# A change to a kernel

A Trainium2 kernel in raw Bass. Each change is traced through the code before it is run; then its result is given, and at the end why.

## The inputs

From the reference program:

~~~python
kernel_name = 'mk_gnn_preln_d1_gnn_r8_5a7bb6'
~~~

The reference program's inputs, by name, type and shape:

~~~text
x: float32 [12500, 16]
src: int32 [400000]
dst: int32 [400000]
edge_attr_8: float32 [400000, 8]
L0_gnn_edge_w: float32 [3, 8, 256]
L0_gnn_edge_b: float32 [3, 256]
L0_gnn_root_w: float32 [3, 16, 16]
L0_gnn_root_b: float32 [3, 16]
L0_gnn_bn_gamma: float32 [2, 16]
L0_gnn_bn_beta: float32 [2, 16]
L0_gnn_pred_w: float32 [16, 16]
L0_gnn_pred_b: float32 [16]
~~~

## The kernel

This version passes the check below. Parts that the changes do not touch are left out, as marked.

~~~python
from contextlib import ExitStack
import concourse.bass as bass
from concourse import mybir
P = 128
ALU = mybir.AluOpType
ACT = mybir.ActivationFunctionType
AX_X = mybir.AxisListType.X
F32 = mybir.dt.float32
F32R = mybir.dt.float32r
I16 = mybir.dt.int16
I32 = mybir.dt.int32
U8 = mybir.dt.uint8
TILES = 25
PICKED = 10
FETCHED = TILES - PICKED
FOLD = 4
FOLD_BITS = 2
BANKS = 4
SLOTS = 5
PAIR = 2
CUT = 13
ROUNDS = 4
QUAD = 4
PARTS = (slice(0, 5), slice(5, 10))
HALF = 5
KEYS = 3
TURNS = 3
BATCH = 3
BATCHES = 3
RESTS = {1: 2, 6: 0, 11: 1}
LEAD = (20, 10, 10)
TRIPLE = 3
WIN = 112
NODE_P = 125
ROOM = 4
SUB = 4
EPS = 1e-5
CREDIT = SLOTS
def gnn_kernel(nc, x, src, dst, edge_attr, edge_w, edge_b, root_w, root_b, gamma, beta, pred_w, pred_b, out):
    N, D = x.shape
    E, F = edge_attr.shape
    L = edge_w.shape[0]
    FD = F * D
    GE = P * TILES
    G = E // GE
    BODIES = G // SLOTS
    PER = N // NODE_P
    CHUNKS = PER // SUB
    CN = NODE_P * SUB
    WINDOWS = -(-N // WIN)
    assert E == G * GE and G == BODIES * SLOTS and FD == P and D * (F + 1) <= 512
    assert N == NODE_P * PER and PER == CHUNKS * SUB and CHUNKS % SLOTS == 0 and CN <= 512
    FINE = -(-N // (P * FOLD))
    SELW = FINE * D
    assert SELW <= 512
    table = nc.dram_tensor("node_table", [N, D], F32, kind="Internal").ap()
    keys = nc.dram_tensor("edge_keys", [G * PICKED, P], I16, kind="Internal").ap()
    def parts(a, tail=""):
        v = a.rearrange(f"(g e) {tail} -> g e {tail}", g=G)
        return [w.rearrange(f"g (p j) {tail} -> g p j {tail}", p=P)
                for w in (v[:, 0:P * FETCHED], v[:, P * FETCHED:GE])]
    src_f, src_p = parts(src)
    dst_f, dst_p = parts(dst)
    ea_f, ea_p = parts(edge_attr, "f")
    cols_f, cols_p = slice(0, FETCHED), slice(FETCHED, TILES)
    with ExitStack() as ctx:
        def sb(name, shape, dt=F32):
            return ctx.enter_context(nc.sbuf_tensor(name, shape, dt))
        def ps(name, shape):
            return ctx.enter_context(nc.psum_tensor(name, shape, F32))
        def sem(name):
            return ctx.enter_context(nc.semaphore(name))
        idx = [sb(f"idx{u}", [P, FETCHED], I32) for u in range(SLOTS)]
        ea = [sb(f"ea{u}", [P, TILES, F]) for u in range(SLOTS)]
        WIDTH = D + FD
        CUTS, WHOLES = CUT * WIDTH, (TILES - CUT) * WIDTH
        ROUND = CUTS // ROUNDS
        WHOLE, SPLIT = slice(0, TILES - CUT), slice(TILES - CUT, TILES)
        EARLY = BATCHES * BATCH
        LATE = slice(EARLY, TILES - CUT)
        assert EARLY <= WHOLE.stop <= FETCHED
        assert CUTS % ROUNDS == 0 and ROUND <= 512
        xbig = sb("xbig", [P, CUTS + PAIR * WHOLES])
        xs = xbig[:, 0:CUTS].rearrange("p (a b) -> p a b", b=WIDTH)
        row_room = sb("row_room", [P, max(WHOLES, PER * D)])
        rows = row_room[0:NODE_P, 0:PER * D].rearrange("p (m d) -> p m d", d=D)
        xw = [xbig[:, CUTS + i * WHOLES:CUTS + (i + 1) * WHOLES].rearrange("p (a b) -> p a b", b=WIDTH)
              for i in range(PAIR)]
        xw.append(row_room[:, 0:WHOLES].rearrange("p (a b) -> p a b", b=WIDTH))
        x_far = xbig[:, 0:CUTS + WHOLES].rearrange("p (a b) -> p a b", b=WIDTH)
        hot = [sb(f"hot{i}", [P, TILES, WIN], F32R) for i in range(PAIR)]
        cut_room = sb("cut_room", [P, max(CUTS, ROOM * SUB * NODE_P)])
        xcut = cut_room[:, 0:CUTS]
        xparts = sb("xparts", [P, 2, CUT, WIDTH], F32R)
# ... lines 95 to 105 left out
        NODES = FOLD * SELW
# ... lines 107 to 111 left out
        GP = G * PICKED
        USED = max(PER * D, NODES)
# ... lines 114 to 145 left out
        eps = sb("eps", [P, 1])
        z = sb("z", [WIN, D + FD])
        z_lower = sb("z_lower", [WIN, D + FD])
        zT = sb("zT", [P, QUAD, WIN])
        zxT = sb("zxT", [D, QUAD, WIN])
# ... lines 151 to 165 left out
        bn_t = sb("bn_t", [D, 1])
        bn_b = sb("bn_b", [D, 1])
        bn_diag = sb("bn_diag", [D, 2 * D])
        far_idx, far_ea, far_rel = (
            distance[i][:].rearrange("p a b -> p (a b)").bitcast(dt)[:, 0:n]
            for i, dt, n in ((0, I32, TILES), (1, F32, TILES * F), (2, F32, TILES)))
        far_ea = far_ea.rearrange("p (j f) -> p j f", f=F)
        far_col = sb("far_col", [P, 1])
        far_col_i = sb("far_col_i", [P, 1], I32)
        bank = [ps(f"bank{i}", [P, 512]) for i in range(8)]
        QUADS = -(-G // QUAD)
        assert QUAD * WIN <= 512
        p_z = bank[0][0:WIN, 0:D + FD]
        p_agg = bank[2][0:D, 0:QUAD * WIN].rearrange("d (q w) -> d q w", w=WIN)
        p_parts = bank[0][0:WIN, 0:2 * (D + FD)]
        Z_T = 2 * (D + FD)
        assert Z_T + 2 * WIN <= 512
        p_zT, p_zxT = bank[0][:, Z_T:Z_T + WIN], bank[0][0:D, Z_T + WIN:Z_T + 2 * WIN]
        p_cut = bank[1][:, 0:ROUND]
        p_sel = [bank[3 + i][:, 0:SELW] for i in range(BANKS)]
        p_t = [bank[i][0:NODE_P, 0:SUB * D].rearrange("p (m d) -> p m d", d=D) for i in range(TURNS)]
        WIDE = TILES * F
        assert PAIR * WIDE + WIN <= 512
        p_ea = [bank[7][:, i * WIDE:(i + 1) * WIDE].rearrange("p (j f) -> p j f", f=F) for i in range(PAIR)]
        p_col = bank[7][:, PAIR * WIDE:PAIR * WIDE + WIN]
        p_norm = bank[6][0:NODE_P, 0:2 * D]
        p_r = [bank[i][0:D, 0:CN].rearrange("d (m p) -> d m p", m=SUB) for i in range(TURNS, 2 * TURNS)]
        s_const = sem("const_loaded")
        s_dst = sem("dst_loaded")
        s_iota = sem("iota_done")
        s_v = sem("vector_step")
# ... lines 197 to 227 left out
        s_nodes = sem("nodes_split")
        s_dist = sem("distances_ready")
        s_low = sem("low_onehot_ready")
        s_pick = sem("tile_picked")
        s_taken = sem("pick_taken")
        s_mask = sem("masks_ready")
        s_xg = sem("picks_summed")
        s_xc = sem("rows_copied")
        s_ea = sem("features_in_psum")
        s_col = sem("columns_in_psum")
        s_hot = sem("onehot_ready")
        s_prod = sem("products_ready")
        s_early = sem("early_products_ready")
        s_batch = [[sem(f"batch{i}_gathered{u}") for u in range(SLOTS)] for i in range(BATCHES)]
        s_seg = sem("segments_summed")
        s_cut = sem("products_cut")
        s_upper = sem("upper_parts_set")
        s_round = sem("upper_round_in_psum")
        s_first_prod = sem("split_products_ready")
        s_lower = sem("lower_parts_set")
        s_zl = sem("lower_sums_copied")
        s_z = sem("sums_joined")
        s_T = sem("sums_transposed")
        s_zT = sem("transposed_copied")
        s_mm = sem("messages_ready")
        s_add = sem("messages_added")
        s_x = sem("x_loaded")
        s_out = sem("output_written")
        s_mark = sem("wait_passed")
        s_fgo = sem("far_group_begun")
        s_fload = sem("far_edges_loaded")
# ... lines 259 to 269 left out
        def chunk_of(c):
            return agg[:, 0:N].rearrange("d (p m) -> d m p", m=PER)[:, bass.ds(c * SUB, SUB), :]
        def run_of(c):
            return agg[:, c * CN:(c + 1) * CN].rearrange("d (m p) -> d m p", m=SUB)
        def bodies(eng):
            for b in range(BODIES):
                yield b, b == 0, b == BODIES - 1
        def node_chunks(eng, n0):
            for c in range(CHUNKS):
                yield c, c % SLOTS, n0 + c
        def quad_of(layer, g):
            return layer * QUADS + g // QUAD
        LATER = FETCHED - EARLY
        def batch_of(j, u):
            return s_batch[j // BATCH][u] if j < EARLY else s_gath[u]
        def land_first(eng, body, u, count):
            for i in range(BATCHES):
                some = min(BATCH, max(0, count - i * BATCH))
                if body * BATCH + some:
                    eng.wait_ge(s_batch[i][u], (body * BATCH + some) * 16)
            if body * LATER + max(0, count - EARLY):
                eng.wait_ge(s_gath[u], (body * LATER + max(0, count - EARLY)) * 16)
        def early_to(layer, g):
            return BATCHES * (sum(G - n for n in LEAD[:layer]) + max(0, g - LEAD[layer] + 1))
        def ends_quad(g):
            return g % QUAD == QUAD - 1 or g == G - 1
        def apart(eng):
            eng.sem_inc(s_mark, 1)
        FAR = WINDOWS - 1
        def farthest(eng):
            eng.wait_ge(s_flag, 1)
            return eng.value_load(far_i[0:1, 0:1], min_val=0, max_val=N)
        @block.sync
        def _(sp):
# ... lines 304 to 312 left out
            def write_table(layer):
                sp.wait_ge(s_rows, layer + 1)
                sp.dma_start(table.rearrange("(p m) d -> p m d", m=PER), rows).then_inc(s_table, 16)
                sp.wait_ge(s_table, layer * 16 + 16)
                sp.wait_ge(s_tail, layer + 1)
                whole = N // P
                by_block = table[0:whole * P, :].rearrange("(m p) d -> p m d", p=P)
                for k in range(FOLD):
                    count = len(range(k, whole, FOLD))
                    sp.dma_start(nodes_raw[:, k, 0:count, :], by_block[:, k::FOLD, :]).then_inc(s_nload, 16)
                sp.dma_start(nodes_raw[0:N - whole * P, whole % FOLD, whole // FOLD, :],
                             table[whole * P:N, :]).then_inc(s_nload, 16)
            def load_far(layer):
                with sp.Fori(0, G) as g:
                    n = layer * G + g
                    sp.wait_ge(s_fgo, n + 1)
                    for cols, of_src, of_ea in ((cols_f, src_f, ea_f), (cols_p, src_p, ea_p)):
                        sp.dma_start(far_idx[:, cols], of_src[bass.ds(g, 1), :, :]
                                     .rearrange("g p j -> (g p) j")).then_inc(s_fload, 16)
                        sp.dma_start(far_ea[:, cols, :], of_ea[bass.ds(g, 1), :, :, :]
                                     .rearrange("g p j f -> (g p) j f")).then_inc(s_fload, 16)
            def load_edges(layer, b, u):
                sp.wait_ge(s_prod, layer * G + b * SLOTS + (u + 1))
                early = early_to(layer, (b - 1) * SLOTS + u) if b else early_to(layer - 1, G - SLOTS + u) if layer else 0
                if early:
                    sp.wait_ge(s_early, early)
                g = bass.ds(b * SLOTS + u, 1)
                sp.dma_start(idx[u][:], src_f[g, :, :].rearrange("g p j -> (g p) j")).then_inc(s_idx[u], 16)
                sp.dma_start(ea[u][:, cols_f, :], ea_f[g, :, :, :]
                             .rearrange("g p j f -> (g p) j f")).then_inc(s_idx[u], 16)
                sp.dma_start(ea[u][:, cols_p, :], ea_p[g, :, :, :]
                             .rearrange("g p j f -> (g p) j f")).then_inc(s_idx[u], 16)
            def load_keys(layer, b, u):
                sp.wait_ge(s_keyd, 16)
                sp.wait_ge(s_low, (layer * G + b * SLOTS) * 2 + (2 * u + 2 * CREDIT - 2))
                sp.dma_start(
                    key[u % KEYS][:].rearrange("p t e -> p (t e)"),
                    keys[bass.ds((b * SLOTS + u) * PICKED, PICKED), :].rearrange("(a t) e -> a (t e)", a=1)
                    .to_broadcast([P, PICKED * P])).then_inc(s_key[u], 16)
            AHEAD = 2
            def load_others(layer):
                for u in range(AHEAD, SLOTS):
                    load_keys(layer, 0, u)
                for b in range(1, BODIES):
                    for u in range(SLOTS):
                        load_edges(layer, b, u)
                        load_keys(layer, b, u)
                far = farthest(sp)
                with sp.If(far > WIN - 1):
                    load_far(layer)
                sp.sem_inc(s_mark, 1)
# ... lines 364 to 383 left out
        def _(pool):
            pool.iota(col_i[:], [[1, P]], base=0, channel_multiplier=0).then_inc(s_iota, 1)
            pool.iota(row_i[:], [[0, 1]], base=0, channel_multiplier=1).then_inc(s_iota, 1)
            for k in range(FOLD):
                pool.iota(low_id_i[:, k:k + 1], [[0, 1]], base=k * P, channel_multiplier=1).then_inc(s_iota, 1)
            def gather_far(layer):
                with pool.Fori(0, G) as g:
                    pool.wait_ge(s_fload, (layer * G + g) * 64 + 64)
                    apart(pool)
                    for j in range(TILES):
                        pool.indirect_dma_start(
                            out=x_far[:, j, 0:D], out_offset=None, in_=table[:, :],
                            in_offset=bass.IndirectOffsetOnAxis(ap=far_idx[:, j:j + 1], axis=0),
                        ).then_inc(s_fgath, 16)
            def multiply(layer, g, i):
                if g >= LEAD[layer]:
                    k = layer * G + g
                    u = g % SLOTS
                    here = slice(i * BATCH, (i + 1) * BATCH)
                    pool.wait_ge(s_batch[i][u], (layer * BODIES + g // SLOTS + 1) * 16 * BATCH)
                    pool.wait_ge(s_seg, k + CREDIT - 2)
                    nc.gpsimd.tensor_tensor(
                        xw[k % TRIPLE][:, here, D:D + FD].rearrange("p j (f d) -> p j f d", d=D),
                        xg[u][:, here, :].unsqueeze(2).to_broadcast([P, BATCH, F, D]),
                        ea[u][:, here, :].unsqueeze(3).to_broadcast([P, BATCH, F, D]), ALU.mult).then_inc(s_early, 1)
            def gather(layer):
                pool.wait_ge(s_table, layer * 16 + 16)
                apart(pool)
                for b in range(BODIES):
                    for u in range(SLOTS):
                        pool.wait_ge(s_idx[u], (layer * BODIES + b) * 48 + 48)
                        pool.wait_ge(s_seg, layer * G + b * SLOTS + (u + 1))
                        apart(pool)
                        for j in range(FETCHED):
                            if j in RESTS:
                                multiply(layer, b * SLOTS + u - (RESTS[j] == BATCHES - 1), RESTS[j])
                                if b * SLOTS + u < LEAD[layer]:
                                    land_first(pool, layer * BODIES + b, u, j)
                            pool.indirect_dma_start(
                                out=xg[u][:, j, :], out_offset=None, in_=table[:, :],
                                in_offset=bass.IndirectOffsetOnAxis(ap=idx[u][:, j:j + 1], axis=0),
                            ).then_inc(batch_of(j, u), 16)
                multiply(layer, G - 1, BATCHES - 1)
                far = farthest(pool)
                with pool.If(far > WIN - 1):
                    gather_far(layer)
                pool.sem_inc(s_mark, 1)
            for layer in range(L):
                gather(layer)
        @block.vector
        def _(dve):
            steps = [0]
            def step(ins):
                steps[0] += 1
                ins.then_inc(s_v, 1)
                dve.wait_ge(s_v, steps[0])
            dve.sem_inc(s_dist, 1)
            for _ in range(2 * CREDIT):
                dve.sem_inc(s_low, 1)
            for _ in range(PICKED):
                dve.sem_inc(s_taken, 1)
            def clear_tail():
                nc.vector.memset(nodes_raw[:, :, N // (P * FOLD):FINE, :], 0.0).then_inc(s_tail, 1)
            for _ in range(CREDIT):
                dve.sem_inc(s_prod, 1)
                dve.sem_inc(s_add, 1)
                dve.sem_inc(s_node, 1)
# ... lines 451 to 500 left out
            def set_weights(layer):
                nc.vector.tensor_copy(w_now[:], w_all[:, bass.ds(layer, 1), :].rearrange("p l o -> p (l o)"))
                nc.vector.tensor_copy(eb_now[:], eb_all[:, bass.ds(layer, 1), :].rearrange("p l o -> p (l o)"))
                nc.vector.tensor_copy(rw_now[:], rw_all[:, bass.ds(layer, 1), :].rearrange("p l o -> p (l o)")
                                      ).then_inc(s_w, 1)
            def root_sums(layer):
                for c, u, n in node_chunks(dve, layer * 2 * CHUNKS):
                    dve.wait_ge(s_root, n + (1 + CREDIT))
                    nc.vector.tensor_scalar(run_of(c), p_r[u % TURNS], rb_all[:, bass.ds(layer, 1)], None,
                                            ALU.add).then_inc(s_node, 1)
                dve.wait_ge(s_node, (layer * 2 + 1) * CHUNKS + CREDIT)
                apart(dve)
            def segments_far(layer):
                with dve.Fori(0, G) as g:
# ... lines 515 to 519 left out
                    dve.wait_ge(s_fload, n * 64 + 64)
                    dve.wait_ge(s_fgath, n * (16 * TILES) + 16 * TILES)
                    products(x_far, x_far[:, :, 0:D], far_ea).then_inc(s_fprod, 1)
                    with dve.Fori(0, FAR) as w:
                        m = n * FAR + w
                        dve.wait_ge(s_fv, done + w * 3 + 1)
                        nc.vector.tensor_scalar(far_rel, far_rel, -float(WIN), None, ALU.add).then_inc(s_fv, 1)
                        nc.vector.tensor_scalar(far_col[:], far_col[:], float(WIN), float(N), ALU.add,
                                                ALU.min).then_inc(s_fv, 1)
                        dve.wait_ge(s_fv, done + w * 3 + 3)
                        onehots(hot[0], far_rel).then_inc(s_fhot, 1)
                        nc.vector.tensor_copy(far_col_i[:], far_col[:]).then_inc(s_fv, 1)
                        dve.wait_ge(s_fv, done + w * 3 + 4)
                        apart(dve)
                        base = dve.value_load(far_col_i[0:1, 0:1], min_val=0, max_val=N)
# ... lines 535 to 538 left out
                        apart(dve)
            def onehots(buf, rel):
                return nc.vector.tensor_tensor(
                    buf[:], p_col.unsqueeze(1).to_broadcast([P, TILES, WIN]),
                    rel.unsqueeze(2).to_broadcast([P, TILES, WIN]), ALU.is_equal)
            def products(buf, rows_of, features):
                tiles = buf.shape[1]
                xj = rows_of.unsqueeze(2).to_broadcast([P, tiles, F, D])
                ef = features.unsqueeze(3).to_broadcast([P, tiles, F, D])
                return nc.vector.tensor_tensor(
                    buf[:, :, D:D + FD].rearrange("p j (f d) -> p j f d", d=D), xj, ef, ALU.mult)
            def split_nodes(layer):
                dve.wait_ge(s_keyd, 16)
                dve.wait_ge(s_nload, (layer + 1) * (16 * (FOLD + 1)))
                nc.vector.tensor_scalar(nodes_cut.bitcast(I32), nodes_raw.bitcast(I32), -(1 << 12), None,
                                        ALU.bitwise_and).then_inc(s_split, 1)
                dve.wait_ge(s_split, layer + 1)
                upper, lower = (nodes[i][:].rearrange("p k d f -> p k f d") for i in (1, 0))
                nc.vector.tensor_copy(upper, nodes_cut)
                nc.vector.tensor_tensor(lower, nodes_raw, nodes_cut, ALU.subtract).then_inc(s_nodes, 1)
                dve.wait_ge(s_nodes, layer + 1)
            def compare_targets(layer, b, u):
                k = layer * G + b * SLOTS + u
                dve.wait_ge(s_seg, k + CREDIT - 1)
                rel = dst_rel[:, bass.ds(b * SLOTS + u, 1), :].rearrange("p g j -> p (g j)")
                onehots(hot[k % PAIR], rel).then_inc(s_hot, 1)
            def set_masks(layer, b, u):
                k = layer * G + b * SLOTS + u
                g = b * SLOTS + u
                dve.wait_ge(s_taken, k * PICKED)
                nc.vector.tensor_tensor(
                    mask[k % PAIR][:], p_col[:, 0:FINE].unsqueeze(1).to_broadcast([P, PICKED, FINE]),
                    fine[:, g * PICKED:(g + 1) * PICKED].unsqueeze(2).to_broadcast([P, PICKED, FINE]),
                    ALU.is_equal).then_inc(s_mask, 1)
            def take_picks(layer, b, u, half, lower_of=None):
# ... lines 574 to 577 left out
                for t in range(t0, t1):
                    dve.wait_ge(s_pick, k * PICKED + t + (1 + PICKED))
                    nc.vector.tensor_tensor(
                        spread[:, t - t0, :, :],
                        mask[k % PAIR][:, t, :].unsqueeze(1).to_broadcast([P, D, FINE]),
                        p_sel[t % BANKS].rearrange("p (d f) -> p d f", d=D), ALU.mult).then_inc(s_taken, 1)
                    if lower_of is not None and t < ROUNDS:
                        take_lower(lower_of, t)
                dve.wait_ge(s_taken, k * PICKED + (t1 + PICKED))
                nc.vector.tensor_reduce(xg[u % SLOTS][:, FETCHED + t0:FETCHED + t1, :],
                                        spread[:, 0:t1 - t0, :, :], AX_X, ALU.add).then_inc(s_xg, 1)
            def multiply_split(layer, b, u):
                k = layer * G + b * SLOTS + u
                body = layer * BODIES + b
                dve.wait_ge(s_ea, k + 1)
                dve.wait_ge(s_gath[u], (body + 1) * 16 * LATER)
                dve.wait_ge(s_xg, k * 2 + 2)
                if k:
                    dve.wait_ge(s_lower, ROUNDS * k)
                products(xs, xg[u][:, SPLIT, :], p_ea[k % PAIR][:, SPLIT, :]).then_inc(s_first_prod, 1)
            def multiply_whole(layer, b, u):
                k = layer * G + b * SLOTS + u
                body = layer * BODIES + b
                dve.wait_ge(s_gath[u], (body + 1) * 16 * LATER)
                dve.wait_ge(s_seg, k + CREDIT - 2)
                if b * SLOTS + u < LEAD[layer]:
                    for i in range(BATCHES):
                        dve.wait_ge(s_batch[i][u], (body + 1) * 16 * BATCH)
                    products(xw[k % TRIPLE], xg[u][:, WHOLE, :], p_ea[k % PAIR][:, WHOLE, :]).then_inc(s_prod, 1)
                else:
                    products(xw[k % TRIPLE][:, LATE, :], xg[u][:, LATE, :],
                             p_ea[k % PAIR][:, LATE, :]).then_inc(s_prod, 1)
            def cut_upper(k):
                dve.wait_ge(s_xc, 2 * k + 1)
                dve.wait_ge(s_first_prod, k + 1)
                if k:
                    dve.wait_ge(s_upper, k)
                nc.vector.tensor_scalar(xcut.bitcast(I32), xbig[:, 0:CUTS].bitcast(I32), -(1 << 12), None,
                                        ALU.bitwise_and).then_inc(s_cut, 1)
            def take_lower(k, r):
                here = slice(r * ROUND, (r + 1) * ROUND)
                lower = xparts[:, 1, :, :].rearrange("p a b -> p (a b)")
                dve.wait_ge(s_round, ROUNDS * k + r + 1)
                dve.wait_ge(s_seg, k + CREDIT)
                nc.vector.tensor_tensor(lower[:, here], xbig[:, here], p_cut, ALU.subtract).then_inc(s_lower, 1)
            def join(k):
                dve.wait_ge(s_zl, k + 1)
                nc.vector.tensor_tensor(z[:], z_lower[:], p_z, ALU.add).then_inc(s_z, 1)
            def add_quad(layer, g):
                group = range(g - g % QUAD, g + 1)
                bases = [dve.value_load(base_i[0:1, i:i + 1], min_val=0, max_val=N - 1) for i in group]
                dve.wait_ge(s_mm, quad_of(layer, g) + 1)
                for i, base in zip(group, bases):
                    here = agg[:, bass.ds(base, WIN)]
                    dve.wait_ge(s_add, layer * G + i + CREDIT)
                    nc.vector.tensor_tensor(here, here, p_agg[:, i % QUAD, :], ALU.add).then_inc(s_add, 1)
            def copy_features(layer, b, u):
                body = layer * BODIES + b + u // SLOTS
                k = layer * G + b * SLOTS + u
                u = u % SLOTS
                dve.wait_ge(s_idx[u], body * 48 + 48)
                dve.wait_ge(s_prod, k + CREDIT - 1)
                nc.vector.tensor_copy(p_ea[k % PAIR], ea[u][:]).then_inc(s_ea, 1)
            def segments(layer):
                copy_features(layer, 0, 0)
# ... lines 643 to 645 left out
                take_picks(layer, 0, 0, 1)
                for b, first, last in bodies(dve):
                    for u in range(SLOTS):
                        another = not (last and u == SLOTS - 1)
                        k = layer * G + b * SLOTS + u
                        multiply_split(layer, b, u)
# ... lines 652 to 668 left out
                add_quad(layer, G - 1)
                dve.wait_ge(s_add, layer * G + (G + CREDIT))
                apart(dve)
                far = farthest(dve)
# ... lines 673 to 681 left out
            BN_STEPS = 6
            for layer in range(L - 1):
                segments(layer)
                taken = [0]
                def link(ins):
                    taken[0] += 1
                    ins.then_inc(s_v, 1)
                    dve.wait_ge(s_v, layer * BN_STEPS + (steps[0] + taken[0]))
# ... lines 690 to 707 left out
                dve.wait_ge(s_norm, layer + 1)
                dve.wait_ge(s_node, (layer * 2 + 2) * CHUNKS + CREDIT)
                apart(dve)
                scale, shift = (p_norm[:, i * D:(i + 1) * D].unsqueeze(1).to_broadcast([NODE_P, PER, D])
# ... lines 712 to 722 left out
            for c, u, n in node_chunks(dve, (2 * L - 1) * CHUNKS):
                dve.wait_ge(s_root, n + (1 + CREDIT))
                nc.vector.tensor_tensor(rows[:, bass.ds(c * SUB, SUB), :], p_t[u % TURNS],
                                        x_nm[:, bass.ds(c * SUB, SUB), :], ALU.add).then_inc(s_node, 1)
            dve.wait_ge(s_node, 2 * L * CHUNKS + CREDIT)
            nc.vector.tensor_tensor(rows, rows, pb[:].unsqueeze(1).to_broadcast([NODE_P, PER, D]),
                                    ALU.add).then_inc(s_rows, 1)
        @block.scalar
        def _(act):
# ... lines 732 to 741 left out
                    c = cb * SLOTS + u
                    nc.scalar.activation(stage[u], rows[:, bass.ds(c * SUB, SUB), :], ACT.Copy).then_inc(s_stage, 1)
                for u in range(SLOTS):
                    c = cb * SLOTS + u
                    act.wait_ge(s_chT, cb * SLOTS + (u + 1))
                    nc.scalar.activation(chunk_of(c), p_r[u % TURNS], ACT.Copy).then_inc(s_first, 1)
            act.wait_ge(s_first, CHUNKS)
            def normed(number, function=ACT.Relu, chunk=run_of, **norm):
                for c, u, n in node_chunks(act, number * CHUNKS):
                    act.wait_ge(s_root, n + 1)
                    nc.scalar.activation(hT[u][:], chunk(c), function, **norm).then_inc(s_hT, 1)
            normed(0)
            def copy_lower(k):
                act.wait_ge(s_seg, k + (1 + CREDIT))
                nc.scalar.activation(z_lower[:], p_parts[:, D + FD:], ACT.Copy).then_inc(s_zl, 1)
            def copy_upper(k):
                act.wait_ge(s_cut, k + 1)
                nc.scalar.activation(xparts[:, 0, :, :].rearrange("p a b -> p (a b)"), xcut, ACT.Copy)
                for r in range(ROUNDS):
                    if k + r:
                        act.wait_ge(s_lower, ROUNDS * k + r)
                    last = nc.scalar.activation(p_cut, xcut[:, r * ROUND:(r + 1) * ROUND], ACT.Copy)
                    last.then_inc(s_round, 1)
                act.wait_ge(s_round, ROUNDS * k + ROUNDS)
                act.sem_inc(s_upper, 1)
            def copy_transposed(s_trans, count, s_copied, place=0):
                act.wait_ge(s_trans, count)
                nc.scalar.activation(zT[:, place, :], p_zT, ACT.Copy)
                nc.scalar.activation(zxT[:, place, :], p_zxT, ACT.Copy).then_inc(s_copied, 1)
            def copy_sums(layer, g):
                if g % QUAD == 0 and layer + g:
                    act.wait_ge(s_mm, quad_of(layer, g))
                copy_transposed(s_T, layer * G + g + 1, s_zT, g % QUAD)
            def copy_segments_far(layer):
                with act.Fori(0, G) as g:
                    with act.Fori(0, FAR) as w:
                        m = (layer * G + g) * FAR + w
                        act.wait_ge(s_fseg, m + 1)
                        nc.scalar.activation(z[:], p_z, ACT.Copy).then_inc(s_fz, 1)
                        copy_transposed(s_fT, m + 1, s_fzT)
            def compare_keys(layer, b, u, half):
                body = layer * BODIES + b + u // SLOTS
                k = layer * G + b * SLOTS + u
                u = u % SLOTS
                tiles = PARTS[half]
                act.wait_ge(s_key[u], body * 16 + 16)
                act.wait_ge(s_pick, k * PICKED + tiles.stop)
                before = k * (4 * FOLD) + half * 2 * FOLD
                act.wait_ge(s_dist, before + 1)
                for f in range(FOLD):
                    nc.scalar.activation(distance[f][:, 0:tiles.stop - tiles.start, :], key[u % KEYS][:, tiles, :], ACT.Abs,
                                         bias=low_id[:, f:f + 1]).then_inc(s_dist, 1)
                for f in range(FOLD):
                    act.wait_ge(s_dist, before + f + 2)
                    nc.scalar.activation(low_hot[:, f, tiles, :], distance[f][:, 0:tiles.stop - tiles.start, :], ACT.Relu,
                                                bias=one[:], scale=-1.0).then_inc(s_dist, 1)
                act.wait_ge(s_dist, before + 2 * FOLD + 1)
                act.sem_inc(s_low, 1)
            def copy_rows(layer, b, u):
                k = layer * G + b * SLOTS + u
                act.wait_ge(s_gath[u], (layer * BODIES + b + 1) * 16 * LATER)
                act.wait_ge(s_xg, k * 2 + 2)
                if k:
                    act.wait_ge(s_lower, ROUNDS * k)
                nc.scalar.activation(xs[:, :, 0:D], xg[u][:, SPLIT, :], ACT.Copy).then_inc(s_xc, 1)
            def copy_other_rows(layer, b, u):
                k = layer * G + b * SLOTS + u
                for i in range(BATCHES):
                    act.wait_ge(s_batch[i][u], (layer * BODIES + b + 1) * 16 * BATCH)
                act.wait_ge(s_gath[u], (layer * BODIES + b + 1) * 16 * LATER)
                act.wait_ge(s_seg, k + CREDIT - 2)
                nc.scalar.activation(xw[k % TRIPLE][:, :, 0:D], xg[u][:, WHOLE, :], ACT.Copy).then_inc(s_xc, 1)
            def copy_segments(layer):
                for u, half in ((0, 0), (0, 1), (1, 0), (1, 1)):
                    compare_keys(layer, 0, u, half)
                for b, first, last in bodies(act):
                    for u in range(SLOTS):
                        k = layer * G + b * SLOTS + u
                        copy_rows(layer, b, u)
                        if not (first and u == 0):
                            copy_lower(k - 1)
                        copy_other_rows(layer, b, u)
                        copy_upper(k)
                        if not (first and u == 0):
                            copy_sums(layer, b * SLOTS + u - 1)
                        if not (last and u >= SLOTS - 2):
                            compare_keys(layer, b, u + 2, 0)
                            compare_keys(layer, b, u + 2, 1)
                copy_lower(layer * G + (G - 1))
                copy_sums(layer, G - 1)
                far = farthest(act)
                with act.If(far > WIN - 1):
                    copy_segments_far(layer)
                act.sem_inc(s_mark, 1)
            for layer in range(L - 1):
                copy_segments(layer)
                for c, u, n in node_chunks(act, (layer * 2 + 1) * CHUNKS):
                    act.wait_ge(s_root, n + (1 + CREDIT))
                    nc.scalar.activation(rows[:, bass.ds(c * SUB, SUB), :], p_t[u % TURNS], ACT.Copy).then_inc(s_node, 1)
                act.wait_ge(s_var, layer + 2)
# ... lines 842 to 846 left out
            normed(2 * L - 1, chunk=chunk_of)
        @block.tensor
        def _(pe):
            for _ in range(PICKED):
                pe.sem_inc(s_pick, 1)
            for _ in range(CREDIT):
                pe.sem_inc(s_root, 1)
                pe.sem_inc(s_seg, 1)
            pe.wait_ge(s_ident, 1)
            pe.wait_ge(s_keyf, 1)
            flat = key_f.rearrange("p g j -> p (g j)")
            for c in range(PICKED):
                if c >= 2:
                    pe.wait_ge(s_key16, c - 1)
                nc.tensor.transpose(bank[c % 2][0:G, 0:P], flat[:, c * G:(c + 1) * G], ident[:]).then_inc(s_keyT, 1)
            def find_bases():
                pe.wait_ge(s_key16, PICKED)
                pe.wait_ge(s_base, 1)
                nc.tensor.transpose(bank[0][0:G, 0:P], low_p[:], ident[:]).then_inc(s_baseT, 1)
                pe.wait_ge(s_base, 2)
                nc.tensor.matmul(bank[1][:, 0:G], ones[0:G, :], low_d[:], start=True, stop=True).then_inc(s_baseT, 1)
                pe.wait_ge(s_base, 3)
                nc.tensor.transpose(bank[0][0:1, 0:P], far_p[:], ident[:]).then_inc(s_baseT, 1)
            for cb in range(CHUNKS // SLOTS):
                if cb == CHUNKS // SLOTS - 2:
                    find_bases()
                for u in range(SLOTS):
                    pe.wait_ge(s_stage, cb * SLOTS + (u + 1))
                    if u >= TURNS:
                        pe.wait_ge(s_first, cb * SLOTS + (u - TURNS + 1))
                    for m in range(SUB):
                        last = nc.tensor.transpose(p_r[u % TURNS][:, m, :], stage[u][:, m, :],
                                                   ident[0:NODE_P, 0:NODE_P])
                    last.then_inc(s_chT, 1)
            pe.wait_ge(s_first, CHUNKS)
            def root_products(layer):
                pe.wait_ge(s_w, layer + 1)
                apart(pe)
                for c, u, n in node_chunks(pe, layer * 2 * CHUNKS):
                    pe.wait_ge(s_hT, layer * CHUNKS + c + 1)
                    pe.wait_ge(s_node, n + (CREDIT - 1))
                    apart(pe)
                    nc.tensor.matmul(p_r[u % TURNS], rw_now[:], hT[u][:], start=True, stop=True).then_inc(s_root, 1)
            root_products(0)
            def sum_tiles(wholes, onehots):
                first, last = SPLIT.start, TILES - 1
                for j in (*range(first, last), *range(first), last):
                    ends = dict(start=j == first, stop=j == last)
                    if j >= first:
                        done = nc.tensor.matmul(p_parts, onehots[:, j, :],
                                                xparts[:, :, j - first, :], **ends)
                    else:
                        nc.tensor.matmul(p_z, onehots[:, j, :].bitcast(F32), wholes[:, j, :], **ends)
                return done
            def sum_tiles_far(products, onehots):
                for j in range(TILES):
                    last = nc.tensor.matmul(p_z, onehots[:, j, :].bitcast(F32), products[:, j, :],
                                            start=j == 0, stop=j == TILES - 1)
                return last
            def transpose_sums():
                nc.tensor.transpose(p_zT, z[:, D:D + FD], ident[0:WIN, 0:WIN])
                return nc.tensor.transpose(p_zxT, z[:, 0:D], ident[0:WIN, 0:WIN])
            def messages(count=1):
                to = p_agg[:, 0:count, :].rearrange("d q w -> d (q w)")
                nc.tensor.matmul(to, w_now[:], zT[:, 0:count, :].rearrange("p q w -> p (q w)"), start=True, stop=False)
                return nc.tensor.matmul(to, eb_now[:], zxT[:, 0:count, :].rearrange("d q w -> d (q w)"),
                                        start=False, stop=True)
            def segment_sums_far(layer):
                with pe.Fori(0, G) as g:
                    pe.wait_ge(s_fprod, layer * G + g + 1)
                    apart(pe)
                    with pe.Fori(0, FAR) as w:
                        m = (layer * G + g) * FAR + w
                        pe.wait_ge(s_fhot, m + 1)
                        sum_tiles_far(x_far, hot[0]).then_inc(s_fseg, 1)
                        pe.wait_ge(s_fz, m + 1)
                        transpose_sums().then_inc(s_fT, 1)
                        pe.wait_ge(s_fzT, m + 1)
                        messages().then_inc(s_fmm, 1)
            def pick(layer, b, u, t):
                k = layer * G + b * SLOTS + u
                for half, tiles in enumerate(PARTS):
                    if t == tiles.start:
                        pe.wait_ge(s_low, k * 2 + (half + 1 + 2 * CREDIT))
                before = t - BANKS if t >= BANKS else max(range(t, PICKED, BANKS)) - PICKED
                pe.wait_ge(s_taken, k * PICKED + (before + 1 + PICKED))
                for f in range(FOLD):
                    for i in (1, 0):
                        last = nc.tensor.matmul(
                            p_sel[t % BANKS], low_hot[:, f, t, :],
                            nodes[i][:, f, :, :].rearrange("p d f -> p (d f)"),
                            start=(f, i) == (0, 1), stop=(f, i) == (FOLD - 1, 0))
                last.then_inc(s_pick, 1)
            def transposes_of(k):
                pe.wait_ge(s_z, k + 1)
                transpose_sums().then_inc(s_T, 1)
            def messages_of(layer, g):
                count = g % QUAD + 1
                pe.wait_ge(s_zT, layer * G + g + 1)
                pe.wait_ge(s_add, layer * G + g - count + 1 + CREDIT)
                messages(count).then_inc(s_mm, 1)
            def segment_sums(layer):
                pe.wait_ge(s_nodes, layer + 1)
                apart(pe)
                pe.wait_ge(s_node, (layer * 2 + 1) * CHUNKS + CREDIT)
                apart(pe)
                for t in range(PICKED):
                    pick(layer, 0, 0, t)
                for b, first, last in bodies(pe):
                    for u in range(SLOTS):
                        k = layer * G + b * SLOTS + u
                        for t in range(PICKED):
                            if not (last and u == SLOTS - 1):
                                pick(layer, b, u + 1, t)
                            if t == 4 and not (first and u == 0):
                                transposes_of(k - 1)
                            if t == 7 and not (first and u == 0) and ends_quad(b * SLOTS + u - 1):
                                messages_of(layer, b * SLOTS + u - 1)
                        pe.wait_ge(s_hot, k + 1)
                        pe.wait_ge(s_xc, 2 * k + 2)
                        pe.wait_ge(s_prod, k + (1 + CREDIT))
                        if b * SLOTS + u >= LEAD[layer]:
                            pe.wait_ge(s_early, early_to(layer, b * SLOTS + u))
                        pe.wait_ge(s_upper, k + 1)
                        pe.wait_ge(s_lower, ROUNDS * k + ROUNDS)
                        if k:
                            pe.wait_ge(s_zT, k)
                        sum_tiles(xw[k % TRIPLE], hot[k % PAIR]).then_inc(s_seg, 1)
                transposes_of(layer * G + (G - 1))
                messages_of(layer, G - 1)
                far = farthest(pe)
                with pe.If(far > WIN - 1):
                    segment_sums_far(layer)
                pe.sem_inc(s_mark, 1)
            for layer in range(L - 1):
                segment_sums(layer)
                pe.wait_ge(s_sum, layer + 1)
                for c, u, n in node_chunks(pe, (layer * 2 + 1) * CHUNKS):
                    pe.wait_ge(s_node, n + (CREDIT - 1))
                    apart(pe)
                    for m in range(SUB):
                        last = nc.tensor.transpose(p_t[u % TURNS][:, m, :], chunk_of(c)[:, m, :], ident[0:D, 0:D])
                    last.then_inc(s_root, 1)
                pe.wait_ge(s_diag, layer + 1)
                apart(pe)
                nc.tensor.matmul(p_norm, ones[0:D, 0:NODE_P], bn_diag[:], start=True, stop=True).then_inc(s_norm, 1)
                root_products(layer + 1)
            segment_sums(L - 1)
            for c, u, n in node_chunks(pe, (2 * L - 1) * CHUNKS):
                pe.wait_ge(s_hT, L * CHUNKS + c + 1)
                pe.wait_ge(s_node, n + (CREDIT - 1))
                apart(pe)
                for m in range(SUB):
                    last = nc.tensor.matmul(p_t[u % TURNS][:, m, :], hT[u][:, m, :], pw[:], start=True, stop=True)
                last.then_inc(s_root, 1)
def kernel(**inputs):
    import numpy as _np
# ... lines 1004 to 1012 left out
    }
    nc = _bacc.Bacc("TRN2", target_bir_lowering=False, num_devices=1)
    arrays, args = {}, []
    for name, a in laid.items():
        a = _np.ascontiguousarray(a)
        arrays[f"in_{name}"] = a
        args.append(nc.dram_tensor(f"in_{name}", a.shape, _mybir.dt.from_np(a.dtype), kind="ExternalInput").ap())
    o = nc.dram_tensor("out_x", w["x"].shape, _mybir.dt.float32, kind="ExternalOutput").ap()
    gnn_kernel(nc, *args, o)
    r = _run(nc, [arrays], core_ids=[0])
    return r.results[0]["out_x"]
~~~

## The check

Each version is built for the chip and then run in the instruction-level simulator with its race detector on. The run must end, and the outputs must be finite and agree with the reference within bounds. A version can fail by a data race, a semaphore race, a deadlock, NaN or inf, wrong values, a read of memory that it has not written, or a refusal by the build. The simulator fills memory that was never written with NaN and refuses most reads of bytes that still belong to an earlier tile. The race detector takes semaphore waits and drains, with what follows from them, as order. Queue order serves between TensorE's matmuls and transposes, except in the row-tile case below; on another engine it does not order a compute instruction's write after an earlier compute instruction's read, whatever the distance. It also counts as data races, when nothing orders them, two engines on one PSUM bank and 32-partition quadrant, reads included; two matmuls from different row tiles of one tiling mode into one bank and quadrant; and two Pool instructions in which different Q7 cores both read or both write the same 16 partitions, the cores being counted from each operand's start partition. A wait on an engine's compute instruction covers its earlier compute instructions. Most reads of SBUF or PSUM bytes last written under another tensor's name are refused, padding included.

## Change 1, to the kernel above

~~~diff
--- before.py
+++ after.py
@@ -30,6 +30,7 @@
 RESTS = {1: 2, 6: 0, 11: 1}
 LEAD = (20, 10, 10)
 TRIPLE = 3
+MIDDLE = 4
 WIN = 112
 NODE_P = 125
 ROOM = 4
@@ -178,6 +179,7 @@
         p_z = bank[0][0:WIN, 0:D + FD]
         p_agg = bank[2][0:D, 0:QUAD * WIN].rearrange("d (q w) -> d q w", w=WIN)
         p_parts = bank[0][0:WIN, 0:2 * (D + FD)]
+        p_part = [p_parts[:, i * (D + FD):(i + 1) * (D + FD)] for i in range(2)]
         Z_T = 2 * (D + FD)
         assert Z_T + 2 * WIN <= 512
         p_zT, p_zxT = bank[0][:, Z_T:Z_T + WIN], bank[0][0:D, Z_T + WIN:Z_T + 2 * WIN]
@@ -240,6 +242,7 @@
         s_early = sem("early_products_ready")
         s_batch = [[sem(f"batch{i}_gathered{u}") for u in range(SLOTS)] for i in range(BATCHES)]
         s_seg = sem("segments_summed")
+        s_whole = sem("whole_tiles_summed")
         s_cut = sem("products_cut")
         s_upper = sem("upper_parts_set")
         s_round = sem("upper_round_in_psum")
@@ -401,7 +404,8 @@
                     u = g % SLOTS
                     here = slice(i * BATCH, (i + 1) * BATCH)
                     pool.wait_ge(s_batch[i][u], (layer * BODIES + g // SLOTS + 1) * 16 * BATCH)
-                    pool.wait_ge(s_seg, k + CREDIT - 2)
+                    if k >= TRIPLE:
+                        pool.wait_ge(s_whole, k - TRIPLE + 1)
                     nc.gpsimd.tensor_tensor(
                         xw[k % TRIPLE][:, here, D:D + FD].rearrange("p j (f d) -> p j f d", d=D),
                         xg[u][:, here, :].unsqueeze(2).to_broadcast([P, BATCH, F, D]),
@@ -599,7 +603,8 @@
                 k = layer * G + b * SLOTS + u
                 body = layer * BODIES + b
                 dve.wait_ge(s_gath[u], (body + 1) * 16 * LATER)
-                dve.wait_ge(s_seg, k + CREDIT - 2)
+                if k >= TRIPLE:
+                    dve.wait_ge(s_whole, k - TRIPLE + 1)
                 if b * SLOTS + u < LEAD[layer]:
                     for i in range(BATCHES):
                         dve.wait_ge(s_batch[i][u], (body + 1) * 16 * BATCH)
@@ -809,7 +814,8 @@
                 for i in range(BATCHES):
                     act.wait_ge(s_batch[i][u], (layer * BODIES + b + 1) * 16 * BATCH)
                 act.wait_ge(s_gath[u], (layer * BODIES + b + 1) * 16 * LATER)
-                act.wait_ge(s_seg, k + CREDIT - 2)
+                if k >= TRIPLE:
+                    act.wait_ge(s_whole, k - TRIPLE + 1)
                 nc.scalar.activation(xw[k % TRIPLE][:, :, 0:D], xg[u][:, WHOLE, :], ACT.Copy).then_inc(s_xc, 1)
             def copy_segments(layer):
                 for u, half in ((0, 0), (0, 1), (1, 0), (1, 1)):
@@ -888,16 +894,19 @@
                     apart(pe)
                     nc.tensor.matmul(p_r[u % TURNS], rw_now[:], hT[u][:], start=True, stop=True).then_inc(s_root, 1)
             root_products(0)
-            def sum_tiles(wholes, onehots):
-                first, last = SPLIT.start, TILES - 1
-                for j in (*range(first, last), *range(first), last):
-                    ends = dict(start=j == first, stop=j == last)
-                    if j >= first:
-                        done = nc.tensor.matmul(p_parts, onehots[:, j, :],
-                                                xparts[:, :, j - first, :], **ends)
-                    else:
-                        nc.tensor.matmul(p_z, onehots[:, j, :].bitcast(F32), wholes[:, j, :], **ends)
-                return done
+            def sum_wholes(wholes, onehots):
+                for j in range(WHOLE.stop):
+                    last = nc.tensor.matmul(p_z, onehots[:, j, :].bitcast(F32), wholes[:, j, :],
+                                            start=j == 0, stop=False)
+                return last
+            def sum_splits(onehots):
+                first = SPLIT.start
+                for i in range(2):
+                    nc.tensor.matmul(p_part[i], onehots[:, first, :], xparts[:, i, 0, :], start=False, stop=False)
+                for j in range(first + 1, TILES):
+                    last = nc.tensor.matmul(p_parts, onehots[:, j, :], xparts[:, :, j - first, :],
+                                            start=False, stop=j == TILES - 1)
+                return last
             def sum_tiles_far(products, onehots):
                 for j in range(TILES):
                     last = nc.tensor.matmul(p_z, onehots[:, j, :].bitcast(F32), products[:, j, :],
@@ -945,6 +954,16 @@
                 pe.wait_ge(s_zT, layer * G + g + 1)
                 pe.wait_ge(s_add, layer * G + g - count + 1 + CREDIT)
                 messages(count).then_inc(s_mm, 1)
+            def wholes_of(layer, g):
+                k = layer * G + g
+                pe.wait_ge(s_hot, k + 1)
+                pe.wait_ge(s_xc, 2 * k + 2)
+                pe.wait_ge(s_prod, k + (1 + CREDIT))
+                if g >= LEAD[layer]:
+                    pe.wait_ge(s_early, early_to(layer, g))
+                if k:
+                    pe.wait_ge(s_z, k)
+                sum_wholes(xw[k % TRIPLE], hot[k % PAIR]).then_inc(s_whole, 1)
             def segment_sums(layer):
                 pe.wait_ge(s_nodes, layer + 1)
                 apart(pe)
@@ -962,16 +981,13 @@
                                 transposes_of(k - 1)
                             if t == 7 and not (first and u == 0) and ends_quad(b * SLOTS + u - 1):
                                 messages_of(layer, b * SLOTS + u - 1)
-                        pe.wait_ge(s_hot, k + 1)
-                        pe.wait_ge(s_xc, 2 * k + 2)
-                        pe.wait_ge(s_prod, k + (1 + CREDIT))
-                        if b * SLOTS + u >= LEAD[layer]:
-                            pe.wait_ge(s_early, early_to(layer, b * SLOTS + u))
+                            if t == MIDDLE:
+                                wholes_of(layer, b * SLOTS + u)
                         pe.wait_ge(s_upper, k + 1)
                         pe.wait_ge(s_lower, ROUNDS * k + ROUNDS)
                         if k:
                             pe.wait_ge(s_zT, k)
-                        sum_tiles(xw[k % TRIPLE], hot[k % PAIR]).then_inc(s_seg, 1)
+                        sum_splits(hot[k % PAIR]).then_inc(s_seg, 1)
                 transposes_of(layer * G + (G - 1))
                 messages_of(layer, G - 1)
                 far = farthest(pe)
~~~

### Trace

1. The diff, hunk by hunk.
- `MIDDLE = 4`: a constant.
- `p_part`: two views of `p_parts`, bank 0.
- `s_whole`: a new semaphore.
- `multiply` (Pool), `multiply_whole` (DVE), `copy_other_rows` (ACT): `wait_ge(s_seg, k + CREDIT - 2)` becomes `wait_ge(s_whole, k - TRIPLE + 1)` for k >= 3. They write `xw[k % 3]`.
- `sum_tiles` becomes `sum_wholes` (12 tiles to `p_z`) and `sum_splits` (13 tiles to `p_part`, `p_parts`), with new start/stop flags.
- `wholes_of`: waits on `s_hot`, `s_xc`, `s_prod`, `s_early`, `s_z`, then increments `s_whole`.
- `segment_sums`: `wholes_of` runs at t == 4. `s_upper`, `s_lower` and `s_zT` are still waited on before `sum_splits`, which increments `s_seg`.

2. Sizes. FD = 128. The assert `Z_T + 2 * WIN <= 512` with `Z_T = 2 * (D + FD)` gives D <= 16. With D = 16, WIDTH = 144. Bank 0 then holds `p_z` in columns 0..143, `p_part[1]` in 144..287, `p_zT` in 288..399 and `p_zxT` in 400..511. The views `p_part[i]` are [112, 144], and their moving operand `xparts[:, i, 0, :]` is [128, 144], so the shapes match. F32R stationary and moving operands are paired as before.

3. Do the start flags lose a sum? `sum_wholes` has `start=j == 0`, which clears the bits of bank 0 in all four quadrants that 112 partitions reach, then sets columns 0..143. The PSUM page of the Trainium skill says a matmul without the first flag adds where the bit is set and overwrites where it is clear. `p_part[0]` with start=False therefore adds to the whole-tile sum. `p_part[1]` meets clear bits and overwrites. The later `p_parts` matmuls add to both.

4. Can another PE instruction disturb those bits between `wholes_of(k)` and `sum_splits`? At t = 4 the order is `pick`, `transposes_of(k - 1)`, `wholes_of(k)`. The transposes into bank 0 precede the clearing matmul. Picks t = 5..9 write banks 3..6, and `messages_of` at t = 7 writes bank 2. Bank 0 gets nothing in between, so the values hold.

5. Is `xw` reused safely? Slot k % 3 was last read by the whole sums of k - 3. Nothing but `sum_wholes` reads `xw` in the near path. Its increments take `s_whole` to k - 2 after group k - 3, and the wait is `s_whole >= k - 2`. At k = 3 that is 1, at k = 4 it is 2, and at the last group k it is k - 2. No credits are given to `s_whole`, and the guard covers k = 0, 1, 2. PE is its only incrementer, in order. The slot is free when the waits pass.

6. Is `hot` still protected? `compare_targets` waits for `s_seg >= k + 4`, which after 5 credits means k - 1 groups done, the last being k - 2. `s_seg` now comes from `sum_splits`, after both halves have read `hot[k % 2]`. That line closes it.

7. Does `wholes_of(k)` overwrite `p_z` before it is consumed? `join(k - 1)` reads `p_z` and increments `s_z` to k, having waited for `s_zl >= k`, which follows ACT's `copy_lower(k - 1)`. The new `s_z >= k` covers both readers of `p_parts`.

8. Bank 0 has another reader: `copy_transposed` on ACT, `nc.scalar.activation(zT[:, place, :], p_zT, ACT.Copy)` and the `zxT` copy, then `s_zT`. The old code waited for `s_zT >= k` before any tile sum. That wait now stands only before `sum_splits`. Does another wait of `wholes_of(k)` imply the copies for k - 1?

9. Trip k = 1. PE at t = 4 waits for `s_z >= 1`, transposes z of group 0 into `p_zT` and `p_zxT`, and increments `s_T` to 1. Next come `s_hot >= 2`, `s_xc >= 4`, `s_prod >= 7` and `s_z >= 1`, then matmuls into bank 0. ACT's order for k = 1 is `copy_rows` (`s_xc` 3), `copy_lower(0)`, `copy_other_rows` (`s_xc` 4), `copy_upper(1)`, then `copy_sums(0)`. `s_xc = 4` is thus reached before `copy_sums(0)` begins. ACT's reads wait for `s_T >= 1` only, which the PE passed just before its matmuls.

10. Remaining routes. `s_hot` and `s_prod` come from DVE, whose printed functions never wait for `s_zT`. DVE could inherit it through `s_mm` in `add_quad`, but `messages_of` for group k - 1 is issued at t = 7, after `wholes_of(k)`. `s_low` for the picks of k + 1 came from `compare_keys` in ACT's trip k - 1, before `copy_sums(k - 1)`. From `LEAD` on, `s_early` comes from Pool, which waits on gathers and `s_whole` of k - 3. `s_taken` for pick 4 needs only pick 0 taken. None covers the copy.

11. A middle trip, k = 6 in layer 0: `wholes_of(6)` needs `s_xc >= 14` and `s_z >= 6`, while `copy_sums(5)` brings `s_zT` to 6 only after `copy_upper(6)`. Its reads cover partitions 0..127 and 0..15 of bank 0, and PE writes partitions 0..111. The columns differ, but bank and quadrants coincide. The PSUM page of the Trainium skill says this pairing collides even at disjoint columns. The same holds in nearly every trip after the first, through the last.

12. Could the earlier point deadlock? `wholes_of(k)` needs `s_prod` of k between picks 4 and 5 of group k + 1. If DVE issued `multiply_whole(k)` after the second half of `take_picks` for k + 1, both would stop. The deciding order is in the left-out lines of `segments`. The halves are (0..4) and (5..9), and pick 4 precedes the stop, so `multiply_whole` placed after the first half is still served. This remains open but unshown. `transposes_of(k - 1)` already needs `s_z >= k`, so that wait adds nothing. At k = 0 `wholes_of` does not need `copy_upper`, and ACT reaches `s_xc = 2` freely.

13. Weighing. Accumulation, `xw` reuse, `hot` reuse and operand shapes hold. The fault shown by printed lines is PE's whole-tile matmuls in bank 0 against ACT's reads of `p_zT` and `p_zxT`, with no wait between them from k = 1 on. A deadlock from the unseen DVE order is possible and ranks below it. The forecast is a data race reported as two engines on bank 0.

Verdict before the run: it fails with a data race (chance of passing: 4 in 100).

### Result

The version failed with a data race.

~~~text
PsumBankConflict: PSUM bank conflict (core 0): Activation READ(bank0) and the earlier PE WRITE(bank0) both use PSUM bank 0, partitions 0-31, and nothing orders them: the earlier instruction is PE instruction #378 and engine Activation is only synchronized with PE instructions through #366.
Prior Instruction I-78519 :  PE Matmult out=[dt.float32@bank0_set:[[512, 112], [1, 144]]] in=[dt.float32@xbig_set+5184:[[5328, 128], [1, 144]], dt.float32@hot1_set+1232:[[2800, 128], [1, 112]]] start_tensor_calc=False stop_tensor_calc=False tile_size=(128, 128) tile_position=(0, 0)  update:S[whole_tiles_summed]++1
Current Instruction I-54748 : ACT Activation wait:S[sums_transposed]>=1 out=[dt.float32@zT_set:[[448, 128], [1, 112]]] in=[dt.float32@bank0_set+288:[[512, 128], [1, 112]], 0, 1, 0] func=ActivationFunctionType.Copy 
~~~

## Trying a fix

Steps 8 to 10 found this. ACT reads `bank0_set+288`, group 0's `p_zT`, after `sums_transposed>=1`, synchronized through PE #366. PE #378 is the last of twelve matmuls of `wholes_of(1)`: 5184 and 1232 are tile 11 of `xw[1]` and `hot[1]`. `wholes_of(k)` needs `s_zT >= k`.

~~~diff
--- before.py
+++ after.py
@@ -963,5 +963,5 @@
                     pe.wait_ge(s_early, early_to(layer, g))
                 if k:
-                    pe.wait_ge(s_z, k)
+                    pe.wait_ge(s_zT, k)
                 sum_wholes(xw[k % TRIPLE], hot[k % PAIR]).then_inc(s_whole, 1)
             def segment_sums(layer):
~~~

`s_zT >= k` follows both ACT copies of group k - 1; `transposes_of(k - 1)` has already waited for `s_z >= k`, so `join` stays covered. The risk is deadlock: within a layer, ACT reaches `copy_sums(k - 1)` only after `copy_upper(k)`. That needs `take_lower` rounds tied to picks 0 to 2 of the next group, issued before t == 4. The left-out DVE order seems compatible, since `wholes_of(1)` already ran. A later hidden fault remains possible. Chance of passing: 86 in 100.

The patched version passed the check.

The run confirms that the added order removes the race and that the patched version ends with correct values; it was not run on a chip. The patch cures the fault. It gives up part of the overlap: from k = 1 on, the whole-tile sums of group k wait for `copy_sums(k - 1)`, which within a layer ACT reaches after `copy_upper(k)`. The later `pe.wait_ge(s_zT, k)` before `sum_splits` is now redundant. The forecast's `take_lower` timing rests partly on left-out calls.

## Why change 1 failed

Two engines on one PSUM bank and quadrant need an order even at disjoint columns. The rule comes from the check and from the PSUM page of the Trainium skill. Before the change, `pe.wait_ge(s_zT, k)` stood ahead of `sum_tiles`, the group's first write to bank 0. A chip would be harmed when the accesses overlap: the page gives `PSUM_COLLISION`, status 1004 and mostly wrong read data (not run on a chip).

The trace in hindsight. The forecast before the run was right, and steps 8 to 11 decided it. Step 9 names the pair that the check reported, and step 10 rightly finds no other wait that covers the copy.

Step 12 left a deadlock open because it rested on the left-out order in `segments`. The patched version keeps that order and the call at t == 4, waits for more than change 1 did, and ends. In the simulator that settles the doubt. The pass also agrees with steps 3, 5 and 6 on the accumulation and the reuse of `xw` and `hot`, which the patch leaves alone.

To carry over. When part of a PE group is issued earlier, keep every order that guarded its first write to the PSUM bank, by the same wait or by another that implies it, and check other engines' reads and writes of any columns of that bank and quadrant.
